# A change to a kernel

A Trainium2 kernel in raw Bass. Each change is traced through the code before it is run; then its result is given, and at the end why.

## The inputs

From the reference program:

~~~python
kernel_name = 'mk_gnn_resnorm_d4_gnn_r8_0df0b2'
~~~

The reference program's inputs, by name, type and shape:

~~~text
x: float32 [12500, 48]
src: int32 [400000]
dst: int32 [400000]
edge_attr_32: float32 [400000, 32]
edge_attr_40: float32 [400000, 40]
edge_weight: float32 [400000]
node_type_119: int32 [12500]
node_vec: float32 [12500]
L0_gnn_W1: float32 [128, 128]
L0_gnn_b1: float32 [128]
L0_gnn_W2: float32 [128, 48]
L0_gnn_b2: float32 [48]
L1_gnn_W: float32 [48, 48]
L1_gnn_b: float32 [48]
L2_gnn_W: float32 [48, 48]
L2_gnn_b: float32 [48]
L3_gnn_W1: float32 [48, 40]
L3_gnn_b1: float32 [48]
L3_gnn_W2: float32 [48, 48]
L3_gnn_b2: float32 [48]
L3_gnn_emb: float32 [119, 32]
L3_gnn_adaptW: float32 [32, 32]
L3_gnn_gamma: float32 [48]
L3_gnn_beta: float32 [48]
~~~

## The kernel

This version passes the check below. Parts that the changes do not touch are left out, as marked.

~~~python
import concourse.bass as bass
from concourse import mybir
from concourse.alu_op_type import AluOpType as ALU
from contextlib import ExitStack
import math
F32, BF16, I32, I16 = mybir.dt.float32, mybir.dt.bfloat16, mybir.dt.int32, mybir.dt.int16
ACT = mybir.ActivationFunctionType
AX = mybir.AxisListType.X
ds = bass.ds
P = 128
CT = 5
NCH = 5
GT = CT * NCH
WN = 32
SPLIT = 3
WK = SPLIT * WN
GE = GT * P
CE = CT * P
F = 48
H0 = 128
EA, EB = 32, 40
NTYPE, G = 119, 32
BW = H0 + G
YW = F + G
MW = F + 1
CUTOFF = 6.0
LN_EPS = 1e-5
# ... lines 28 to 40 stand in the diff
        self.NT = e // P
        self.NG = e // GE
        assert self.NG * GE == e and self.NG <= P
# ... lines 44 to 48 left out
        self.begin = [sum(GROUPS[:q]) for q in range(PARTS)]
# ... lines 50 to 59 left out
def links(eng, sem, base=0):
    count = [0]
    def link(ins):
        count[0] += 1
        ins.then_inc(sem, 1)
        eng.wait_ge(sem, base + count[0])
    return link
def bc(ap, shape):
    return ap.to_broadcast(shape)
def gnn(nc, a, out):
    pl = Plan(*a["size"])
    N, E, NT, NG, NB, NP = pl.N, pl.E, pl.NT, pl.NG, pl.NB, pl.NP
    def dram(name, shape, dt=F32):
        return nc.dram_tensor(name, shape, dt, kind="Internal").ap()
    d = dict(
# ... lines 75 to 84 left out
        gates=dram("gates", [P, NT, F]),
# ... lines 86 to 90 left out
    with ctx:
        def sb(name, shape, dt=F32):
            return ctx.enter_context(nc.sbuf_tensor(name, shape, dt))
        r = dict(
# ... lines 95 to 105 left out
            mult=sb("mult", [P, NB]),
# ... lines 107 to 111 left out
        ps = ctx.enter_context(nc.psum_tensor("ps", [P, 8 * BANK], F32))
        with nc.sbuf_tensor("degrow", [1, NP], F32) as degrow:
            r["degrow"] = degrow
            prologue(nc, pl, a, d, r, ps)
            pass0(nc, pl, a, d, r, ps)
# ... lines 117 to 126 stand in the diff
        epilogue3(nc, pl, a, d, r, ps, out)
class Stage:
# ... lines 129 to 137 left out
    def sb(self, name, shape, dt=F32):
        return self.ctx.enter_context(self.nc.sbuf_tensor(f"{self.name}_{name}", shape, dt))
    def sem(self, name):
        self.sems.append(self.nc.alloc_semaphore(f"{self.name}_{name}"))
        return self.sems[-1]
    def block(self):
        return self.ctx.enter_context(self.nc.Block())
def prologue(nc, pl, a, d, r, ps):
    NT, NG, E, NB = pl.NT, pl.NG, pl.E, pl.NB
# ... lines 147 to 149 left out
    KX = 65
    HALVES = [(0, (CB + 1) // 2), ((CB + 1) // 2, CB)]
    bank = ps[:, :].rearrange("p (b c) -> p b c", c=BANK)
    with Stage(nc, "pro") as s:
# ... lines 154 to 156 left out
        lo = s.sb("lo", [NG, NCH])
# ... lines 158 to 168 left out
        w1 = s.sb("w1", [KX, 2, H0])
# ... lines 170 to 178 left out
        pads, w_in, embp, embr = s.sem("pads"), s.sem("w_in"), s.sem("embp"), s.sem("embr")
# ... lines 180 to 312 left out
def load_group(eng, who, pl, r, g):
    if who not in r["regs"]:
        r["regs"][who] = [eng.alloc_register(f"{who}_meta{i}") for i in range(NCH + 3)]
    regs = r["regs"][who]
    eng.load(regs, r["meta"][0:1, ds(g, 1), :])
    most = pl.NG * pl.NR
    limits = [(0, pl.NP - WN)] * NCH + [(1, pl.NR), (0, most), (0, most)]
    if who not in r["kept"]:
        r["kept"][who] = [eng.alloc_register(f"{who}_kept{i}") for i in range(2)]
    kept = r["kept"][who]
    for count, reg in zip(kept, regs[NCH + 1:]):
        eng.reg_alu(count, reg, 2 ** most.bit_length() - 1, ALU.bitwise_and)
    v = [eng.snap(reg, min_val=lo, max_val=hi) for reg, (lo, hi) in zip(regs[0:NCH + 1] + kept, limits)]
    return v[0:NCH], v[NCH], v[NCH + 1], v[NCH + 2]
# ... lines 327 to 329 left out
def chunk_cols(c):
    return slice(c * CT, (c + 1) * CT)
def chunk_edges(c):
    return slice(c * CE, (c + 1) * CE)
def pass0(nc, pl, a, d, r, ps):
    NG, NB, NT = pl.NG, pl.NB, pl.NT
# ... lines 336 to 363 left out
        w_in, win_in = s.sem("w_in"), s.sem("win_in")
# ... lines 365 to 601 left out
def epilogue0(nc, pl, a, d, r, ps):
# ... lines 603 to 606 left out
    with Stage(nc, "e0") as s:
        w2 = s.sb("w2", [H0, F])
        b2 = s.sb("b2", [P, F])
        degt = s.sb("degt", [NB, P])
        bias = s.sb("bias", [P, 2, RUN, F])
# ... lines 612 to 617 left out
        deg1 = s.sb("deg1", [P, NB])
        root = s.sb("root", [P, NB])
# ... lines 620 to 623 left out
        w_in, deg_out, deg_in, degp_ready, indeg_set = (s.sem(k) for k in ("w_in", "deg_out", "deg_in", "degp_ready", "indeg_set"))
        eps_set, deg_ready, root_ready, ci_ready = (s.sem(k) for k in ("eps_set", "deg_ready", "root_ready", "ci_ready"))
# ... lines 626 to 689 left out
        def _(dve):
# ... lines 691 to 714 left out
            def scale(c):
# ... lines 716 to 720 left out
                v.tensor_tensor(xs, xs, per_block(rstd[:, b:b + k], k), ALU.mult).then_inc(normed, 1)
            for c in range(n + 2):
# ... lines 723 to 726 left out
                if c >= 2:
                    scale(c - 2)
# ... lines 729 to 740 stand in the diff
    totals = [ps[:, (4 + q // PB) * BANK + q % PB * NB:(4 + q // PB) * BANK + (q % PB + 1) * NB] for q in range(PARTS)]
    acc = r["acc"]
    cuts = sorted(set(pl.begin + [RT, NB, NG]))
    segments = [(lo, hi, [q for q in range(PARTS) if pl.begin[q] <= lo][-1]) for lo, hi in zip(cuts, cuts[1:])]
    with Stage(nc, "l1") as s:
# ... lines 746 to 760 left out
        earlier = s.sb("earlier", [P, P], BF16)
# ... lines 762 to 768 left out
        tile_no = s.sb("tile_no", [P, RT])
        begun = s.sb("begun", [MOST, PARTS, NB])
# ... lines 771 to 797 stand in the diff
        ohe_ready, acc_ready = s.sem("ohe_ready"), s.sem("acc_ready")
# ... lines 799 to 804 left out
            "self_sd", "self_rel", "self_rank", "self_prep", "self_blk"))
# ... lines 806 to 815 stand in the diff
                for c in range(NCH):
                    t0 = g * GT + c * CT
# ... lines 818 to 836 stand in the diff
            sp.wait_ge(blk_out, PARTS * 16)
        @block.scalar
        def _(act):
# ... lines 840 to 889 stand in the diff
                _starts, rounds, before, _last = load_group(pool, "pool", pl, r, g)
                for c in range(NCH):
                    pool.wait_ge(sd_in[c], (g + 1) * 16)
                    pool.wait_ge(row_free, before * NCH + c + 1)
                    pool.nop(nofuse=True)
# ... lines 895 to 898 left out
        def _(dve):
            v = nc.vector
            dve.sem_inc(sd_used, 1)
            dve.sem_inc(acc_added, 1)
            dve.sem_inc(self_rel, 1)
# ... lines 904 to 915 stand in the diff
            v.tensor_scalar(has_none[:, :], r["indeg"][:, :], 0.0, None, ALU.is_le).then_inc(none_set, 1)
            v.tensor_copy(count_row, r["iota_row"][:, :]).then_inc(count_set, 1)
            prep = links(dve, self_prep)
            prep(v.memset(blk[:, :, :], 0))
            prep(v.tensor_scalar(tile_p[:, :], r["iota_p"][:, :], float(RT), None, ALU.mult))
# ... lines 921 to 929 left out
            for q in range(PARTS):
                v.tensor_tensor_scan(last_tile[:, q, :], ones[:, 0:NB], tilesf[:, q, :], 0.0, ALU.mult, ALU.add).then_inc(self_prep, 1)
# ... lines 932 to 937 left out
            def group(g, part, turning, numbering):
                starts, rounds, before, _last = load_group(dve, "dve", pl, r, g)
# ... lines 940 to 981 left out
                if turning:
                    dve.wait_ge(lone_turned, g + 2)
                    dve.wait_ge(acc_added, before * NCH + 1)
                    mine = acc[0:F, ds(g * P, P)]
# ... lines 986 to 999 left out
            for lo, hi, part in segments:
                if lo == 0:
                    dve.wait_ge(acc_zero, 4)
# ... lines 1003 to 1011 stand in the diff
        def _(pe):
# ... lines 1013 to 1019 stand in the diff
            for q in range(PARTS):
# ... lines 1021 to 1049 stand in the diff
                        pe.nop(nofuse=True)
# ... lines 1051 to 1058 stand in the diff
                    pe.wait_ge(acc_added, n + 1)
                    pe.wait_ge(ohe_ready, w + g + 1)
                    for c in range(NCH):
                        pe.wait_ge(gat[c], (g + 1) * 16 * CT)
                        for j in range(CT):
                            last = t.matmul(hacc[:, c, :], rows[:, c * CT + j, :], ohe[:, c * CT + j, :],
                                            start=(j == 0), stop=(j == CT - 1))
                        last.then_inc(row_free, 1)
                    pe.wait_ge(row_free, n + NCH + 5)
                    pe.sem_inc(acc_ready, 1)
            for lo, hi, part in segments:
                if lo == pl.begin[part]:
                    pe.wait_ge(first_set, 1)
                    pe.wait_ge(cum_read, pl.begin[part] * NCH + 1)
# ... lines 1073 to 1077 left out
def epilogue1(nc, pl, a, d, r, ps):
# ... lines 1079 to 1082 left out
    with Stage(nc, "e1") as s:
        wt = s.sb("wt", [F, F])
        b1 = s.sb("b1", [P, F])
# ... lines 1086 to 1088 left out
        pt = s.sb("pt", [P, NB, G])
        parts = s.sb("parts", [P, NB, SPLIT, YW], BF16)
# ... lines 1091 to 1094 left out
        deg1 = s.sb("deg1", [P, NB])
        root = s.sb("root", [P, NB])
# ... lines 1097 to 1099 left out
        w_in, eps_set, deg_ready, root_ready, cj_ready = (s.sem(k) for k in ("w_in", "eps_set", "deg_ready", "root_ready", "cj_ready"))
# ... lines 1101 to 1103 left out
        pt_in, p_high, p_rest, p_mid, high_made, rest_made, mid_made = (s.sem(k) for k in (
# ... lines 1105 to 1108 left out
        def _(sp):
# ... lines 1110 to 1112 left out
            for c, (b, k) in enumerate(runs):
                sp.wait_ge(y_ready, c + 1)
                sp.dma_start(d["y2"][b * P:(b + k) * P, :, :].rearrange("(b p) q f -> p b (q f)", p=P),
                             parts[:, b:b + k, :, :].rearrange("p b q f -> p b (q f)")).then_inc(y_out, 16)
            sp.wait_ge(y_out, n * 16)
        @block.tensor
        def _(pe):
            pe.wait_ge(w_in, 32)
            for c, (b, k) in enumerate(runs):
                if c >= 2:
                    pe.wait_ge(taken, c - 1)
                for j in range(k):
                    last = nc.tensor.matmul(um[c % 2][:, j, :], acc[0:F, (b + j) * P:(b + j + 1) * P], wt[:, :], start=True, stop=True)
                last.then_inc(mm, 1)
        @block.gpsimd
        def _(pool):
# ... lines 1129 to 1136 stand in the diff
                g.tensor_tensor(y[:, b:b + k, :], y[:, b:b + k, :], parts[:, b:b + k, 0, 0:F], ALU.subtract).then_inc(rest_made, 1)
            def take_mid(c):
# ... lines 1139 to 1144 stand in the diff
                if c < n:
                    b, k = runs[c]
                    pool.wait_ge(normed, c + 1)
                    g.tensor_tensor(y[:, b:b + k, :], x[:, b:b + k, :], per_block(r["dis"][:, b:b + k], k), ALU.mult).then_inc(scaled, 1)
                if 1 <= c <= n:
                    take_high(c - 1)
                if c >= 2:
# ... lines 1152 to 1163 stand in the diff
                    b, k = runs[c]
                    act.wait_ge(centred, c + 1)
                    if c >= 2:
                        act.wait_ge(var_ready, c - 1)
                    nc.scalar.activation(sq[:, c % 2, 0:k, :], x[:, b:b + k, :], ACT.Square).then_inc(sq_ready, 1)
                if 1 <= c <= n:
# ... lines 1170 to 1175 stand in the diff
                    nc.scalar.activation(parts[:, b:b + k, 1, 0:F], y[:, b:b + k, :], ACT.Copy).then_inc(mid_made, 1)
                if 3 <= c < n + 3:
                    b, k = runs[c - 3]
                    act.wait_ge(scaled, c - 2)
                    nc.scalar.activation(parts[:, b:b + k, 0, 0:F], y[:, b:b + k, :], ACT.Copy).then_inc(high_made, 1)
        @block.vector
        def _(dve):
            v = nc.vector
            v.memset(eps[:, :], LN_EPS).then_inc(eps_set, 1)
            v.tensor_scalar(deg1[:, :], r["indeg"][:, :], 1.0, None, ALU.max).then_inc(deg_ready, 1)
            dve.wait_ge(root_ready, 1)
            v.reciprocal(cj[:, :], root[:, :]).then_inc(cj_ready, 1)
            dve.wait_ge(cj_ready, 1)
            dve.wait_ge(w_in, 32)
# ... lines 1190 to 1206 left out
            def scale(c):
# ... lines 1208 to 1224 left out
def load_places(eng, who, pl, r, blk, n, first, count):
    if who not in r["regs"]:
        r["regs"][who] = [eng.alloc_register(f"{who}{i}") for i in range(max(RB))]
# ... lines 1228 to 1230 left out
def scatter_pass(nc, pl, a, d, r, ps, layer):
# ... lines 1232 to 1237 stand in the diff
    look = [ps[:, c * BANK:c * BANK + CT * LW].rearrange("p (t f) -> p t f", f=LW) for c in range(NCH)]
    red = [ps[:, (NCH + k) * BANK:(NCH + k) * BANK + RB[0] * MW] for k in range(2)]
    count_row = ps[:, 7 * BANK:7 * BANK + P]
    first = [sum(RB[:b]) for b in range(len(RB))]
# ... lines 1242 to 1245 left out
    with Stage(nc, f"l{layer}") as s:
# ... lines 1247 to 1259 left out
        edge_in = s.sem("edge_in")
# ... lines 1261 to 1273 left out
        ord_in = [s.sem(f"ord_in{b}") for b in range(len(RB))]
        blk_in = s.sem("blk_in")
        ohs_ready, red_ready, agg_added = s.sem("ohs_ready"), s.sem("red_ready"), s.sem("agg_added")
        if gated:
            gin = s.sb("gin", [P, 2, GT, F])
            gate = s.sb("gate", [P, GT, MW])
            cwg = s.sb("cwg", [P, GT])
            cwa = s.sb("cwa", [P, GT])
            coef_ready, gate_ready = s.sem("coef_ready"), s.sem("gate_ready")
        else:
# ... lines 1284 to 1289 stand in the diff
            def load_order(n):
                sp.wait_ge(agg_added, n * RT + 2)
                sp.wait_ge(blk_in, (n + 1) * 16)
                sp.nop(nofuse=True)
                sp.dma_start(blk[:, ds(n % 2, 1), :, 0:RB[0]].rearrange("o q b k -> o (q b) k"), d["blocks"][ds(n, 1), :].rearrange("o (b k) -> o b k", k=RB[0])).then_inc(blk_in, 16)
                for b in range(len(RB)):
                    sp.wait_ge(red_ready, n * len(RB) + b + 1)
                    sp.nop(nofuse=True)
                    sp.dma_start(ordb[b][:, :, :], order[:, ds(n * RT + first[b], RB[b]), :]).then_inc(ord_in[b], 16)
            def load_edges(g):
                starts, rounds, before, _last = load_group(sp, "sp", pl, r, g)
                sp.wait_ge(group_done, g + 1)
                sp.nop(nofuse=True)
                sp.dma_start(dstb[:, ds((g % 2) * GE, GE)], d["ids16"][0:1, ds(g * GE, GE)].to_broadcast([WK, GE])).then_inc(ids_in, 16)
                with sp.Fori(0, rounds) as k:
                    w = before + k
                    sp.wait_ge(win_used, w + 1)
                    sp.nop(nofuse=True)
                    for c in range(NCH):
                        sp.dma_start(win[:, ds((w % 2) * SET + c * LW, LW)], table[ds(window_at(nc, pl, starts[c], k), WN), :, :].rearrange("n q f -> q n f")).then_inc(win_in, 16)
# ... lines 1310 to 1323 stand in the diff
                    load_edges(g)
                    for c in range(NCH):
                        sp.wait_ge(sc[c], begin * CT * 16)
                    load_order(g - READ0)
                with sp.Fori(begin + 1, begin + GROUPS[part]) as g:
                    load_edges(g)
                    load_order(g - READ0)
            for c in range(NCH):
                sp.wait_ge(sc[c], NG * CT * 16)
            with sp.Fori(NG - READ0, pl.NS) as n:
# ... lines 1334 to 1339 stand in the diff
                    pool.wait_ge(u_ready, g * NCH + c + 1)
                    if gated:
                        pool.wait_ge(look_taken, g * NCH + c + 1)
                    pool.nop(nofuse=True)
# ... lines 1344 to 1349 left out
        def _(dve):
            v = nc.vector
            dve.sem_inc(group_done, 2)
            dve.sem_inc(self_nid, 1)
            dve.sem_inc(agg_added, RT + 2)
# ... lines 1355 to 1369 left out
            def block_digits(n, b):
                lo = ordb[b][:, :, MW:OW]
                dve.wait_ge(ord_in[b], (n + 1) * 16)
                v.tensor_tensor(ohs[b][:, :, :], bc(count_row[:, None, :], [P, RB[b], P]), bc(lo, [P, RB[b], P]), ALU.is_equal).then_inc(ohs_ready, 1)
            def block_sums(n, b):
# ... lines 1375 to 1378 left out
                dve.wait_ge(red_ready, n * len(RB) + b + 1 + len(RB))
                for k in range(RB[b]):
                    nth = first[b] + k
                    dve.wait_ge(agg_added, n * RT + nth + (RT + 1 if nth else RT + 2))
                    cols = agg[:, ds(places[k] + (nth % 2) * WIDE, MW)]
                    v.tensor_tensor(cols, cols, red[b % 2][:, k * MW:(k + 1) * MW], ALU.add).then_inc(agg_added, 1)
            def group(g, reading, late, head):
                n = g - READ0
                _starts, rounds, before, last = load_group(dve, "dve", pl, r, g)
                dve.wait_ge(self_nid, before + g + 1)
# ... lines 1389 to 1396 stand in the diff
                    dve.wait_ge(self_nid, w + g + 2)
# ... lines 1398 to 1403 left out
                def take(c):
                    dve.wait_ge(look_ready, last * NCH + NCH + c + 1)
                    if gated:
                        dve.wait_ge(gate_ready, g * NCH + c + 1)
                        dve.wait_ge(u_ready, g * NCH + c + 1)
                        v.tensor_tensor(msg[:, chunk_cols(c), 0:MW], look[c], gate[:, chunk_cols(c), :], ALU.mult).then_inc(look_taken, 1)
                    else:
# ... lines 1411 to 1417 stand in the diff
                for c in range(NCH):
                    take(c)
                    if reading and not head and c <= LAST:
# ... lines 1421 to 1425 left out
                dve.sem_inc(group_done, 1)
                if not gated:
                    v.tensor_reduce(r["adapt"][:, ds(g * GT, GT)], prod[:, :, :], AX, ALU.add).then_inc(logit_made, 1)
# ... lines 1429 to 1438 left out
            for part in range(1, PARTS):
                begin = pl.begin[part]
# ... lines 1441 to 1454 left out
        def _(pe):
            t = nc.tensor
# ... lines 1457 to 1462 stand in the diff
                pe.wait_ge(ord_in[b], (n + 1) * 16)
                pe.wait_ge(agg_added, n * RT + RT + 2 + (first[b - 1] if b >= 2 else first[LAST] - RT if b == 0 else 0))
                for k in range(RB[b]):
# ... lines 1466 to 1471 stand in the diff
                    w = before + k
                    n = w * NCH
                    pe.wait_ge(win_in, (w + 1) * 16 * NCH)
                    for c in range(NCH):
                        pe.wait_ge(oht_ready, n + c + 1)
                        pe.wait_ge(look_zero, g * NCH + c + 1)
                        for j in range(CT):
                            done = t.matmul(look[c][:, j, :], oht[:, c * CE + j * P:c * CE + (j + 1) * P],
                                            win[:, ds((w % 2) * SET + c * LW, LW)], start=False, stop=False, skip_group_check=True)
# ... lines 1481 to 1488 stand in the diff
                    block_reduce(g - READ0, b)
            with pe.Fori(NG - READ0, pl.NS) as n:
                for b in range(len(RB)):
# ... lines 1492 to 1500 stand in the diff
                        done = nc.scalar.activation(gate[:, t, 0:F], gin[:, ds(g % 2, 1), t, :].rearrange("p o f -> p (o f)"), ACT.Identity,
                                                    bias=cwa[:, t:t + 1], scale=cwg[:, t:t + 1])
                    done.then_inc(gate_ready, 1)
                def begin(c):
                    if not head:
                        act.wait_ge(sc[c], g * (CT * 16))
                    cols = ds(g * GT + c * CT, CT)
                    if not gated:
                        act.wait_ge(look_ready, last * NCH + NCH + c + 1)
                        nc.scalar.activation(msg[:, chunk_cols(c), 0:F], look[c][:, :, 0:F], ACT.Copy)
                    nc.scalar.activation(msg[:, chunk_cols(c), MW:OW], r["lof"][:, cols].rearrange("p (t o) -> p t o", o=1), ACT.Copy)
                    nc.scalar.activation(uring[:, chunk_cols(c)], r["uidx"][:, cols], ACT.Copy).then_inc(u_ready, 1)
                def clear_look(c):
# ... lines 1514 to 1520 stand in the diff
                begin(0)
                for c in range(1, NCH):
# ... lines 1523 to 1534 stand in the diff
    n = len(runs)
    x = r["x"]
    F2 = 2 * F
    with Stage(nc, "e2") as s:
        wt = s.sb("wt", [F2, F2])
        b1 = s.sb("b1", [P, F])
        sums = [r["agg"][:, k * NB * MW:(k + 1) * NB * MW].rearrange("p (b f) -> p b f", f=MW) for k in range(2)]
        both = s.sb("both", [P, NB, F])
# ... lines 1543 to 1546 left out
        parts = s.sb("parts", [P, NB, SPLIT, MW], BF16)
# ... lines 1548 to 1554 left out
        w_set, w_in, eps_set, mult_set = (s.sem(k) for k in ("w_set", "w_in", "eps_set", "mult_set"))
# ... lines 1556 to 1573 left out
        def _(pe):
            t = nc.tensor
            def turn(c):
# ... lines 1577 to 1580 left out
                for j in range(0, k, 2):
                    last = t.transpose(xtp[c % 2][:, j // 2 * P:(j // 2 + 1) * P], both[:, b + j:b + j + 2, :].rearrange("p b f -> p (b f)"), r["ident"][:, :])
# ... lines 1583 to 1607 left out
                    g.tensor_tensor(ht[:, b:b + k, 0:F], x[:, b:b + k, :], per_block(r["mult"][:, b:b + k], k), ALU.mult).then_inc(scaled, 1)
# ... lines 1609 to 1650 left out
            v.tensor_copy(ht[:, :, F:MW], r["mult"][:, :].rearrange("p (b o) -> p b o", o=1)).then_inc(mult_set, 1)
# ... lines 1652 to 1683 left out
def epilogue3(nc, pl, a, d, r, ps, out):
    NB, N = pl.NB, pl.N
# ... lines 1686 to 1693 left out
        both = s.sb("both", [P, NB, MW])
# ... lines 1695 to 1703 left out
        w_in, eps_set, both_ready, totals, rtots = (s.sem(k) for k in ("w_in", "eps_set", "both_ready", "totals", "rtots"))
# ... lines 1705 to 1858 left out
        dist=i["edge_weight"].reshape(-1, P).T,
        types=np.pad(i["node_type_119"], (0, pad)).reshape(1, -1),
        mult=np.pad(i["node_vec"], (0, pad)).reshape(-1, P).T,
        W1_0=i["L0_gnn_W1"], b1_0=i["L0_gnn_b1"], W2_0=i["L0_gnn_W2"], b2_0=i["L0_gnn_b2"],
        WT_1=i["L1_gnn_W"].T, b_1=i["L1_gnn_b"], WT_2=i["L2_gnn_W"].T, b_2=i["L2_gnn_b"],
        W1T_3=i["L3_gnn_W1"].T, b1_3=i["L3_gnn_b1"], W2T_3=i["L3_gnn_W2"].T, b2_3=i["L3_gnn_b2"],
# ... lines 1865 to 1876 left out
~~~

## The check

Each version is built for the chip and then run in the instruction-level simulator with its race detector on. The run must end, and the outputs must be finite and agree with the reference within bounds. A version can fail by a data race, a semaphore race, a deadlock, NaN or inf, wrong values, a read of memory that it has not written, or a refusal by the build. The simulator fills memory that was never written with NaN and refuses most reads of bytes that still belong to an earlier tile.

## Change 1, to the kernel above

~~~diff
--- before.py
+++ after.py
@@ -28,13 +28,15 @@
 BANK = 512
 AHEAD = 3
 ROUND_BIT = 512
-GROUPS = (65, 29, 14, 8, 5, 4)
+GROUPS = (40, 28, 20, 15, 12, 10)
 PARTS = len(GROUPS)
 OW = MW + 1
-RB = (10, 10, 10, 10, 10, 10)
+RB = (10, 10, 10, 10)
 LINE = 16
 RT = sum(RB)
 RUN = 10
+GATES2 = (39, 0, 0)
+GATES3 = (8, 31, 78)
 class Plan:
     def __init__(self, n, e):
         self.N, self.E = n, e
@@ -117,10 +119,9 @@
             epilogue0(nc, pl, a, d, r, ps)
         r["uidx"] = sb("uidx", [P, NT], I32)
         r["lof"] = sb("lof", [P, NT], BF16)
-        r["cw"] = sb("cw", [P, NT])
-        r["adapt"] = sb("adapt", [P, NT])
         pass1(nc, pl, a, d, r, ps)
         epilogue1(nc, pl, a, d, r, ps)
+        r["adapt"] = sb("adapt", [P, NT])
         pass2(nc, pl, a, d, r, ps)
         epilogue2(nc, pl, a, d, r, ps)
         pass3(nc, pl, a, d, r, ps)
@@ -729,12 +730,10 @@
 def pass1(nc, pl, a, d, r, ps):
     NG, NB, TT = pl.NG, pl.NB, pl.TT
     MOST = max(pl.steps)
-    assert GROUPS[0] >= RT and pl.begin[2] > GROUPS[0]
+    assert GROUPS[0] == RT
     hacc = ps[0:F, 0:NCH * WN].rearrange("p (c n) -> p c n", n=WN)
     cumf = ps[:, BANK:BANK + CT * NB]
     cum = cumf.rearrange("p (t b) -> p t b", b=NB)
-    EV = (CT + 1) // 2
-    HE = EV * P
     count_row = ps[:, 2 * BANK:2 * BANK + P]
     lone_t = ps[0:F, 3 * BANK:3 * BANK + P]
     PB = BANK // NB
@@ -771,27 +770,11 @@
         block_no = s.sb("block_no", [MOST, PARTS, RT])
         blk = s.sb("blk", [MOST, PARTS, RT], I32)
         zero = s.sb("zero", [P, pl.ZT * OW])
-        eat = s.sb("eat", [2 * EB, 2 * NCH * HE])
-        w1 = s.sb("w1", [2 * EB, 2 * F])
-        w2 = s.sb("w2", [2 * F + 1, 2 * F])
-        b1 = s.sb("b1", [2 * F, 1])
-        sil = s.sb("sil", [2 * F + 1, 2, HE])
-        gate = s.sb("gate", [P, 2, GT, F])
-        under = r["adapt"]
-        six = s.sb("six", [P, 1])
-        half = s.sb("half", [P, 1])
-        minus_half_pi = s.sb("minus_half_pi", [P, 1])
-        cw = r["cw"][:, :]
-        zps = [ps[0:2 * F, (4 + k) * BANK:(4 + k) * BANK + HE] for k in range(2)]
-        gps = [ps[:, (6 + k) * BANK:(6 + k) * BANK + CT * F] for k in range(2)]
         lone = s.sb("lone", [P, F])
         has_none = s.sb("has_none", [P, NB])
         none_set, acc_zero, lone_made, lone_turned, lone_added = (s.sem(k) for k in (
             "none_set", "acc_zero", "lone_made", "lone_turned", "lone_added"))
-        weights_set, w_in, dist_in, ea_in, hist_in = (s.sem(k) for k in ("weights_set", "w_in", "dist_in", "ea_in", "hist_in"))
-        z_ready, sil_ready, gate_ready, gate_copied, gate_out = (s.sem(k) for k in (
-            "z_ready", "sil_ready", "gate_ready", "gate_copied", "gate_out"))
-        self_cut, cut_ready = s.sem("self_cut"), s.sem("cut_ready")
+        hist_in = s.sem("hist_in")
         sd_in, gat = ([s.sem(f"{k}{c}") for c in range(NCH)] for k in ("sd_in", "gat"))
         zs, z_out = s.sem("zs"), s.sem("z_out")
         row_free = s.sem("row_free")
@@ -806,10 +789,6 @@
         block = s.block()
         @block.sync
         def _(sp):
-            def load_features(g):
-                sp.wait_ge(z_ready, (g + 1) * NCH)
-                sp.nop(nofuse=True)
-                sp.dma_start(eat[:, ds((g % 2) * (NCH * HE), NCH * HE)], a["ea40P"][:, ds(g * (NCH * HE), NCH * HE)]).then_inc(ea_in, 16)
             def load_ids(g, before):
                 sp.wait_ge(sd_used, g + 1)
                 sp.nop(nofuse=True)
@@ -818,19 +797,9 @@
                     sp.wait_ge(row_free, before * NCH + c + 1)
                     sp.nop(nofuse=True)
                     sp.dma_start(sd[:, chunk_cols(c), :], a["sd"][:, ds(t0, CT), :]).then_inc(sd_in[c], 16)
-            with sp.Fori(0, 1) as g:
+            with sp.Fori(0, NG) as g:
                 _starts, rounds, before, _last = load_group(sp, "sp", pl, r, g)
                 load_ids(g, before)
-                load_features(g)
-                sp.wait_ge(ea_in, (g + 1) * 16)
-                sp.nop(nofuse=True)
-            sp.dma_start(under[:, :], a["dist"]).then_inc(dist_in, 16)
-            with sp.Fori(1, NG) as g:
-                _starts, rounds, before, _last = load_group(sp, "sp", pl, r, g)
-                load_features(g)
-                load_ids(g, before)
-                sp.wait_ge(ea_in, (g + 1) * 16)
-                sp.nop(nofuse=True)
             sp.wait_ge(blk_ready, RT + 1)
             for q, (step0, steps) in enumerate(zip(pl.step0, pl.steps)):
                 sp.dma_start(d["blocks"][step0:step0 + steps, :], blk[0:steps, q, :]).then_inc(blk_out, 16)
@@ -840,50 +809,14 @@
             order = d["order"].rearrange("(p t) f -> p (t f)", t=TT)
             KZ = pl.ZT * OW
             act.dma_start(hist[:, :, :], d["hist"]).then_inc(hist_in, 16)
-            act.sem_inc(gate_copied, 2)
-            act.sem_inc(gate_out, 32)
-            act.wait_ge(weights_set, 1)
-            for k in range(2):
-                act.dma_start(w1[k * EB:(k + 1) * EB, k * F:(k + 1) * F], a["W1T_3"]).then_inc(w_in, 16)
-                act.dma_start(w2[k * F:(k + 1) * F, k * F:(k + 1) * F], a["W2T_3"]).then_inc(w_in, 16)
-                act.dma_start(w2[2 * F:2 * F + 1, k * F:(k + 1) * F], a["b2_3"].rearrange("(o f) -> o f", o=1)).then_inc(w_in, 16)
-                act.dma_start(b1[k * F:(k + 1) * F, :], a["b1_3"].rearrange("(f o) -> f o", o=1)).then_inc(w_in, 16)
             act.wait_ge(zs, 1)
             for k in range(4):
                 nc.scalar.activation(acc[0:F, k * (pl.NP // 4):(k + 1) * (pl.NP // 4)], bc(zero[0:F, 0:1], [F, pl.NP // 4]), ACT.Copy).then_inc(acc_zero, 1)
-            act.wait_ge(w_in, 8 * 16)
-            def make_gates(g):
-                def silu(c):
-                    act.wait_ge(z_ready, (g + 2) * NCH + c + 1)
-                    nc.scalar.activation(sil[0:2 * F, c % 2, :], zps[c % 2], ACT.Silu, bias=b1[:, :]).then_inc(sil_ready, 1)
-                def copy_gates(c):
-                    act.wait_ge(gate_ready, g * NCH + c + 1)
-                    nc.scalar.activation(gate[:, ds(g % 2, 1), chunk_cols(c), :].rearrange("p o t f -> p (o t f)"), gps[c % 2], ACT.Copy).then_inc(gate_copied, 1)
-                silu(0)
-                silu(1)
-                for c in range(NCH):
-                    copy_gates(c)
-                    if c + 2 < NCH:
-                        silu(c + 2)
-                act.wait_ge(gate_copied, (g + 1) * NCH + 2)
-                act.wait_ge(gate_out, (g + 2) * 16)
-                act.nop(nofuse=True)
-                act.dma_start(d["gates"][:, ds(g * GT, GT), :].rearrange("p t f -> p (t f)"),
-                              gate[:, ds(g % 2, 1), :, :].rearrange("p o t f -> p (o t f)")).then_inc(gate_out, 16)
+            with act.Fori(0, NG) as g:
                 act.wait_ge(hot_ready, (g + 1) * NCH)
                 act.nop(nofuse=True)
                 act.dma_start(order[:, ds(g * KZ, KZ)], zero[:, :]).then_inc(z_out, 16)
-            with act.Fori(0, GROUPS[0]) as g:
-                make_gates(g)
-            act.wait_ge(dist_in, 16)
-            cut = links(act, self_cut)
-            cut(nc.scalar.activation(under[:, :], under[:, :], ACT.Relu, bias=six[:, :], scale=-1.0))
-            cut(nc.scalar.activation(cw, under[:, :], ACT.Sin, bias=minus_half_pi[:, :], scale=math.pi / CUTOFF))
-            nc.scalar.activation(cw, cw, ACT.Identity, bias=half[:, :], scale=0.5).then_inc(cut_ready, 1)
-            with act.Fori(GROUPS[0], NG) as g:
-                make_gates(g)
             act.wait_ge(z_out, NG * 16)
-            act.wait_ge(gate_out, (NG + 2) * 16)
         @block.gpsimd
         def _(pool):
             with pool.Fori(0, NG) as g:
@@ -904,12 +837,6 @@
             dve.sem_inc(cum_read, 1)
             dve.sem_inc(lone_added, 1)
             v.memset(ones[:, :], 1.0).then_inc(ones_set, 1)
-            v.memset(w1[:, :], 0.0)
-            v.memset(w2[:, :], 0.0)
-            v.memset(sil[:, :, :], 1.0).then_inc(weights_set, 1)
-            v.memset(six[:, :], CUTOFF)
-            v.memset(half[:, :], 0.5)
-            v.memset(minus_half_pi[:, :], -math.pi / 2)
             v.memset(zero[:, :], 0.0).then_inc(zs, 1)
             v.tensor_scalar(earlier[:, :], r["iota_row"][:, :], r["iota_p"][:, :], None, ALU.is_gt)
             v.tensor_scalar(notearlier[:, :], r["iota_row"][:, :], r["iota_p"][:, :], None, ALU.is_le).then_inc(ones_set, 1)
@@ -1003,9 +930,6 @@
                 if lo == RT:
                     dve.wait_ge(blk_ready, RT)
                     v.tensor_scalar(blk[:, :, :], block_no[:, :, :], float(MW), float(-MW), ALU.mult, ALU.add).then_inc(blk_ready, 1)
-                if lo == pl.begin[2]:
-                    dve.wait_ge(cut_ready, 1)
-                    v.scalar_tensor_tensor(cw, under[:, :], 0.0, cw, ALU.is_gt, ALU.mult)
                 with dve.Fori(lo, hi) as g:
                     group(g, part, hi <= NB, hi <= RT)
         @block.tensor
@@ -1013,7 +937,6 @@
             t = nc.tensor
             pe.sem_inc(row_free, 5)
             pe.sem_inc(rank_done, 5)
-            pe.sem_inc(z_ready, 2 * NCH)
             pe.sem_inc(lone_turned, 1)
             pe.wait_ge(ones_set, 2)
             pe.wait_ge(hist_in, 16)
@@ -1021,29 +944,13 @@
                 for j in range(CT):
                     done = t.matmul(totals[q], ones[:, :], hist[:, q, j * NB:(j + 1) * NB], start=(j == 0), stop=(j == CT - 1))
             done.then_inc(totals_ready, 1)
-            pe.wait_ge(w_in, 8 * 16)
             def group(g, turning):
                 _starts, rounds, before, _last = load_group(pe, "pe", pl, r, g)
-                def hidden(c):
-                    pe.wait_ge(ea_in, (g + 1) * 16)
-                    pe.nop(nofuse=True)
-                    t.matmul(zps[c % 2], w1[:, :], eat[:, ds((g % 2) * (NCH * HE) + c * HE, HE)], start=True, stop=True).then_inc(z_ready, 1)
-                def gates(c):
-                    m = g * NCH + c
-                    pe.wait_ge(sil_ready, m + 1)
-                    pe.wait_ge(gate_copied, m + (1 if c else 2))
-                    for j in range(EV):
-                        wide = F * min(2, CT - 2 * j)
-                        last = t.matmul(gps[c % 2][:, 2 * j * F:2 * j * F + wide], sil[:, c % 2, j * P:(j + 1) * P], w2[:, 0:wide], start=True, stop=True)
-                    last.then_inc(gate_ready, 1)
                 def count_on(c, tri):
                     return t.matmul(cumf, tri[:, :], hot[:, c, :, :].rearrange("p t b -> p (t b)"), start=False, stop=False, skip_group_check=True)
-                hidden(0)
-                hidden(1)
                 for c in range(NCH):
                     pe.wait_ge(hot_ready, g * NCH + c + 1)
                     count_on(c, earlier).then_inc(cum_ready, 1)
-                    gates(c)
                     if turning and c == 1:
                         pe.wait_ge(lone_made, g + 1)
                         pe.wait_ge(lone_added, g + 1)
@@ -1051,8 +958,6 @@
                         t.transpose(lone_t, lone[:, :], r["ident"][:, :]).then_inc(lone_turned, 1)
                     pe.wait_ge(cum_read, g * NCH + c + 2)
                     count_on(c, notearlier).then_inc(rank_done, 1)
-                    if c + 2 < NCH:
-                        hidden(c + 2)
                 with pe.Fori(0, rounds) as k:
                     w = before + k
                     n = w * NCH
@@ -1129,8 +1034,6 @@
             g = nc.gpsimd
             pool.wait_ge(p_high, 1)
             g.tensor_tensor(pt[:, :, :], pt[:, :, :], parts[:, :, 0, F:YW], ALU.subtract).then_inc(p_rest, 1)
-            pool.wait_ge(p_mid, 1)
-            g.tensor_tensor(parts[:, :, 2, F:YW], pt[:, :, :], parts[:, :, 1, F:YW], ALU.subtract).then_inc(p_rest, 1)
             def take_high(c):
                 b, k = runs[c]
                 pool.wait_ge(high_made, c + 1)
@@ -1139,6 +1042,8 @@
                 b, k = runs[c]
                 pool.wait_ge(mid_made, c + 1)
                 if c == 0:
+                    pool.wait_ge(p_mid, 1)
+                    g.tensor_tensor(parts[:, :, 2, F:YW], pt[:, :, :], parts[:, :, 1, F:YW], ALU.subtract).then_inc(p_rest, 1)
                     pool.wait_ge(p_rest, 2)
                 g.tensor_tensor(parts[:, b:b + k, 2, 0:F], y[:, b:b + k, :], parts[:, b:b + k, 1, 0:F], ALU.subtract).then_inc(y_ready, 1)
             for c in range(n + 2):
@@ -1152,12 +1057,10 @@
                     take_mid(c - 2)
         @block.scalar
         def _(act):
+            act.wait_ge(deg_ready, 1)
+            nc.scalar.activation(root[:, :], deg1[:, :], ACT.Sqrt).then_inc(root_ready, 1)
             act.wait_ge(pt_in, 16)
             nc.scalar.activation(parts[:, :, 0, F:YW], pt[:, :, :], ACT.Copy).then_inc(p_high, 1)
-            act.wait_ge(deg_ready, 1)
-            nc.scalar.activation(root[:, :], deg1[:, :], ACT.Sqrt).then_inc(root_ready, 1)
-            act.wait_ge(p_rest, 1)
-            nc.scalar.activation(parts[:, :, 1, F:YW], pt[:, :, :], ACT.Copy).then_inc(p_mid, 1)
             act.wait_ge(eps_set, 1)
             for c in range(n + 4):
                 if c < n:
@@ -1170,6 +1073,9 @@
                     b, k = runs[c - 1]
                     act.wait_ge(var_ready, c)
                     nc.scalar.activation(std[:, b:b + k], squares[:, b:b + k], ACT.Sqrt, bias=eps[:, :], scale=1.0 / F).then_inc(std_ready, 1)
+                if c == 2:
+                    act.wait_ge(p_rest, 1)
+                    nc.scalar.activation(parts[:, :, 1, F:YW], pt[:, :, :], ACT.Copy).then_inc(p_mid, 1)
                 if c >= 4:
                     b, k = runs[c - 4]
                     act.wait_ge(rest_made, c - 3)
@@ -1232,6 +1138,19 @@
     NG, NB, NT, TT = pl.NG, pl.NB, pl.NT, pl.TT
     READ0 = GROUPS[0]
     gated = layer == 3
+    EV = (CT + 1) // 2
+    HE = EV * P
+    pairs, singles, job0 = (GATES3 if gated else GATES2)
+    JOBS = pairs + singles
+    assert JOBS < READ0 and 2 * GATES2[0] + GATES2[1] == GATES3[2] and job0 + 2 * pairs + singles == (NG if gated else GATES3[2])
+    EDGE = 32 if gated else 16
+    spans = [(begin, end, many) for begin, end, many in ((0, pairs, 2), (pairs, JOBS, 1)) if end > begin]
+    def stores(h):
+        return pairs * NCH + singles * ((NCH + 1 - h) // 2)
+    def item0(g, many):
+        return g * (2 * NCH) if many == 2 else (g + pairs) * NCH
+    def job(g, many, j):
+        return job0 + many * g + j if many == 2 else job0 + pairs + g
     table = d["htab"] if gated else d["y2"]
     LW = MW if gated else YW
     SET = NCH * LW
@@ -1284,6 +1203,24 @@
             esr = s.sb("esr", [P, 2, GT, G])
             prod = s.sb("prod", [P, GT, G])
             logit_made = s.sem("logit_made")
+        eat = s.sb("eat", [2 * EB, 2, NCH, HE])
+        w1 = s.sb("w1", [2 * EB, 2 * F])
+        w2 = s.sb("w2", [2 * F + 1, 2 * F])
+        b1 = s.sb("b1", [2 * F, 1])
+        sil = s.sb("sil", [2 * F + 1, 2, HE])
+        made = s.sb("made", [P, 2, CT * F])
+        zps = ps[0:2 * F, NCH * BANK:NCH * BANK + HE]
+        gps = ps[:, (NCH + 1) * BANK:(NCH + 1) * BANK + CT * F]
+        weights_set, w_in = s.sem("weights_set"), s.sem("w_in")
+        ea_in = [[s.sem(f"ea_in{j}{c}") for c in range(NCH)] for j in range(2)]
+        z_ready, sil_ready, made_ready, made_copied = (s.sem(k) for k in ("z_ready", "sil_ready", "made_ready", "made_copied"))
+        made_out = [s.sem(f"made_out{h}") for h in range(2)]
+        if gated:
+            six, half, minus_half_pi = (s.sb(k, [P, 1]) for k in ("six", "half", "minus_half_pi"))
+            dist = s.sb("dist", [P, 2, GT])
+            under = s.sb("under", [P, 2, GT])
+            cut = s.sb("cut", [P, 2, GT])
+            self_cut, cut_made, self_coef = s.sem("self_cut"), s.sem("cut_made"), s.sem("self_coef")
         block = s.block()
         @block.sync
         def _(sp):
@@ -1310,14 +1247,28 @@
                     sp.wait_ge(win_in, (w + 1) * 16 * NCH)
                     sp.nop(nofuse=True)
                 if gated:
+                    sp.dma_start(dist[:, ds(g % 2, 1), :].rearrange("p o t -> p (o t)"), a["dist"][:, ds(g * GT, GT)]).then_inc(edge_in, 16)
                     sp.dma_start(gin[:, ds(g % 2, 1), :, :].rearrange("p o t f -> p (o t f)"), d["gates"][:, ds(g * GT, GT), :].rearrange("p t f -> p (t f)")).then_inc(edge_in, 16)
                 else:
                     sp.dma_start(esr[:, ds(g % 2, 1), :, :].rearrange("p o t f -> p (o t f)"), d["esrc"][:, ds(g * GT, GT), :].rearrange("p t f -> p (t f)")).then_inc(edge_in, 16)
                 sp.wait_ge(ids_in, (g + 1) * 16)
-                sp.wait_ge(edge_in, (g + 1) * 16)
                 sp.nop(nofuse=True)
-            with sp.Fori(0, READ0) as g:
+                sp.wait_ge(edge_in, (g + 1) * EDGE)
+                sp.nop(nofuse=True)
+            def load_features(g, many):
+                for j in range(many):
+                    for c in range(NCH):
+                        sp.wait_ge(z_ready, item0(g, many) + (j * NCH + c + 1 if many == 2 else NCH + c + 1))
+                        sp.nop(nofuse=True)
+                        sp.dma_start(eat[:, j, c, :], a["ea40P"][:, ds(job(g, many, j) * (NCH * HE) + c * HE, HE)]).then_inc(ea_in[j][c], 16)
+            for begin, end, many in spans:
+                with sp.Fori(begin, end) as g:
+                    load_edges(g)
+                    load_features(g, many)
+            with sp.Fori(JOBS, READ0) as g:
                 load_edges(g)
+            for h in range(2):
+                sp.wait_ge(made_out[h], stores(h) * 16 + 16)
             for part in range(1, PARTS):
                 begin = pl.begin[part]
                 with sp.Fori(begin, begin + 1) as g:
@@ -1334,6 +1285,13 @@
                 load_order(n)
         @block.gpsimd
         def _(pool):
+            pool.memset(w1[:, :], 0.0)
+            pool.memset(w2[:, :], 0.0)
+            if gated:
+                pool.memset(six[:, :], CUTOFF)
+                pool.memset(half[:, :], 0.5)
+                pool.memset(minus_half_pi[:, :], -math.pi / 2)
+            pool.memset(sil[:, :, :], 1.0).then_inc(weights_set, 1)
             pool.wait_ge(zeros_set, 1)
             with pool.Fori(0, NG) as g:
                 for c in range(NCH):
@@ -1389,8 +1347,12 @@
                 v.tensor_scalar(nid[:, :], r["basef"][0:WK, ds(g, 1), :].rearrange("p o c -> p (o c)"), in_win[:, :], None, ALU.add).then_inc(self_nid, 1)
                 if gated:
                     mine = ds(g * GT, GT)
-                    v.tensor_copy(cwg[:, :], r["cw"][:, mine])
-                    v.tensor_tensor(cwa[:, :], r["cw"][:, mine], r["adapt"][:, mine], ALU.mult).then_inc(coef_ready, 1)
+                    dve.wait_ge(cut_made, g + 1)
+                    slot = ds(g % 2, 1)
+                    v.scalar_tensor_tensor(cwg[:, :], under[:, slot, :].rearrange("p o t -> p (o t)"), 0.0,
+                                           cut[:, slot, :].rearrange("p o t -> p (o t)"), ALU.is_gt, ALU.mult).then_inc(self_coef, 1)
+                    dve.wait_ge(self_coef, g + 1)
+                    v.tensor_tensor(cwa[:, :], cwg[:, :], r["adapt"][:, mine], ALU.mult).then_inc(coef_ready, 1)
                 with dve.Fori(0, rounds) as k:
                     w = before + k
                     m = w * NCH
@@ -1411,7 +1373,7 @@
                         dve.wait_ge(u_ready, g * NCH + c + 1)
                         v.tensor_tensor(prod[:, chunk_cols(c), :], look[c][:, :, F:YW], esr[:, ds(g % 2, 1), chunk_cols(c), :].rearrange("p o t f -> p (o t) f"), ALU.mult).then_inc(look_taken, 1)
                 if not gated:
-                    dve.wait_ge(edge_in, (g + 1) * 16)
+                    dve.wait_ge(edge_in, (g + 1) * EDGE)
                     dve.wait_ge(logit_made, g + 1)
                 if late:
                     block_sums(n - 1, LAST)
@@ -1457,6 +1419,7 @@
             pe.sem_inc(look_ready, 5)
             pe.sem_inc(win_used, 2)
             pe.sem_inc(red_ready, len(RB))
+            pe.sem_inc(z_ready, 2 * NCH)
             pe.wait_ge(zeros_set, 1)
             def block_reduce(n, b):
                 pe.wait_ge(ohs_ready, n * len(RB) + b + 1)
@@ -1466,6 +1429,23 @@
                     done = t.matmul(red[b % 2][:, k * MW:(k + 1) * MW], ohs[b][:, k, :],
                                     ordb[b][:, k, 0:MW], start=True, stop=True)
                 done.then_inc(red_ready, 1)
+            def make_hidden(g, many, i):
+                pe.wait_ge(ea_in[i // NCH][i % NCH], (g + 1) * 16)
+                pe.wait_ge(sil_ready, item0(g, many) + i + 1)
+                t.matmul(zps, w1[:, :], eat[:, i // NCH, i % NCH, :], start=True, stop=True).then_inc(z_ready, 1)
+            def make_gates(g, many, i):
+                pe.wait_ge(sil_ready, item0(g, many) + i + 2)
+                pe.wait_ge(made_copied, item0(g, many) + i + 1)
+                for q in range(EV):
+                    wide = F * min(2, CT - 2 * q)
+                    done = t.matmul(gps[:, 2 * q * F:2 * q * F + wide], sil[:, i % 2, q * P:(q + 1) * P], w2[:, 0:wide], start=True, stop=True)
+                done.then_inc(made_ready, 1)
+            def jobs(g, many):
+                make_hidden(g, many, 0)
+                for i in range(many * NCH):
+                    if i + 1 < many * NCH:
+                        make_hidden(g, many, i + 1)
+                    make_gates(g, many, i)
             def look_up(g):
                 _starts, rounds, before, last_round = load_group(pe, "pe", pl, r, g)
                 with pe.Fori(0, rounds) as k:
@@ -1481,8 +1461,15 @@
                         done.then_inc(look_ready, 1)
                     pe.wait_ge(look_ready, n + NCH + 5)
                     pe.sem_inc(win_used, 1)
-            with pe.Fori(0, READ0) as g:
+            with pe.Fori(0, 1) as g:
                 look_up(g)
+            pe.wait_ge(w_in, 8 * 16)
+            for begin, end, many in spans:
+                with pe.Fori(begin + 1, end + 1) as g:
+                    look_up(g)
+                    jobs(g - 1, many)
+            assert JOBS + 1 == READ0
+            pe.wait_ge(made_copied, (2 * pairs + singles) * NCH + 1)
             with pe.Fori(READ0, NG) as g:
                 look_up(g)
                 for b in range(len(RB)):
@@ -1492,9 +1479,50 @@
                     block_reduce(n, b)
         @block.scalar
         def _(act):
+            act.sem_inc(sil_ready, 1)
+            act.sem_inc(made_copied, 1)
+            for h in range(2):
+                act.sem_inc(made_out[h], 16)
+            act.wait_ge(weights_set, 1)
+            for k in range(2):
+                act.dma_start(w1[k * EB:(k + 1) * EB, k * F:(k + 1) * F], a["W1T_3"]).then_inc(w_in, 16)
+                act.dma_start(w2[k * F:(k + 1) * F, k * F:(k + 1) * F], a["W2T_3"]).then_inc(w_in, 16)
+                act.dma_start(w2[2 * F:2 * F + 1, k * F:(k + 1) * F], a["b2_3"].rearrange("(o f) -> o f", o=1)).then_inc(w_in, 16)
+                act.dma_start(b1[k * F:(k + 1) * F, :], a["b1_3"].rearrange("(f o) -> f o", o=1)).then_inc(w_in, 16)
             act.wait_ge(zeros_set, 1)
             act.sem_inc(look_zero, NCH)
-            def group(g, head):
+            def cut_weights(g):
+                slot = ds(g % 2, 1)
+                act.wait_ge(edge_in, (g + 1) * EDGE)
+                act.nop(nofuse=True)
+                nc.scalar.activation(under[:, slot, :], dist[:, slot, :], ACT.Relu, bias=six[:, :], scale=-1.0).then_inc(self_cut, 1)
+                act.wait_ge(self_cut, g * 2 + 1)
+                act.nop(nofuse=True)
+                nc.scalar.activation(cut[:, slot, :], under[:, slot, :], ACT.Sin, bias=minus_half_pi[:, :], scale=math.pi / CUTOFF).then_inc(self_cut, 1)
+                act.wait_ge(self_cut, g * 2 + 2)
+                act.nop(nofuse=True)
+                nc.scalar.activation(cut[:, slot, :], cut[:, slot, :], ACT.Identity, bias=half[:, :], scale=0.5).then_inc(cut_made, 1)
+            def silu(g, many, i):
+                act.wait_ge(z_ready, item0(g, many) + i + 1 + 2 * NCH)
+                nc.scalar.activation(sil[0:2 * F, i % 2, :], zps, ACT.Silu, bias=b1[:, :]).then_inc(sil_ready, 1)
+            def copy_made(g, many, i):
+                j, c, h = i // NCH, i % NCH, i % 2
+                act.wait_ge(made_ready, item0(g, many) + i + 1)
+                act.nop(nofuse=True)
+                act.wait_ge(made_out[h], (g * NCH + i // 2 if many == 2 else pairs * NCH + (g - pairs) * ((NCH + 1 - h) // 2) + i // 2) * 16 + 16)
+                nc.scalar.activation(made[:, h, :], gps, ACT.Copy).then_inc(made_copied, 1)
+                act.wait_ge(made_copied, item0(g, many) + i + 2)
+                act.nop(nofuse=True)
+                act.dma_start(d["gates"][:, ds(job(g, many, j) * GT + c * CT, CT), :].rearrange("p t f -> p (t f)"), made[:, h, :]).then_inc(made_out[h], 16)
+            def jobs(g, many):
+                silu(g, many, 0)
+                for i in range(many * NCH):
+                    if i + 1 < many * NCH:
+                        silu(g, many, i + 1)
+                    copy_made(g, many, i)
+            if gated:
+                cut_weights(0)
+            def group(g, head, many):
                 _starts, _rounds, _before, last = load_group(act, "act", pl, r, g)
                 def make_gates(c):
                     for t in range(c * CT, (c + 1) * CT):
@@ -1514,7 +1542,7 @@
                     act.wait_ge(look_taken, g * NCH + c + 1)
                     nc.scalar.activation(look[c], bc(zero[:, :].rearrange("p (t f) -> p t f", f=1), [P, CT, LW]), ACT.Copy).then_inc(look_zero, 1)
                 if gated:
-                    act.wait_ge(edge_in, (g + 1) * 16)
+                    act.wait_ge(edge_in, (g + 1) * EDGE)
                     act.wait_ge(coef_ready, g + 1)
                     for c in range(NCH):
                         make_gates(c)
@@ -1523,12 +1551,24 @@
                     begin(c)
                     clear_look(c - 1)
                 clear_look(NCH - 1)
+                if gated and many >= 0:
+                    cut_weights(g + 1)
+                if many > 0:
+                    jobs(g, many)
             with act.Fori(0, 1) as g:
-                group(g, True)
+                group(g, True, 2)
             for k in range(4):
                 nc.scalar.activation(agg[:, k * (WIDE // 2):(k + 1) * (WIDE // 2)], bc(zero[:, 0:1], [P, WIDE // 2]), ACT.Copy).then_inc(agg_zero, 1)
-            with act.Fori(1, NG) as g:
-                group(g, False)
+            for begin, end, many in spans:
+                with act.Fori(max(begin, 1), end) as g:
+                    group(g, False, many)
+            with act.Fori(JOBS, NG - 1) as g:
+                group(g, False, 0)
+            with act.Fori(NG - 1, NG) as g:
+                group(g, False, -1)
+            act.wait_ge(w_in, 8 * 16)
+            for h in range(2):
+                act.wait_ge(made_out[h], stores(h) * 16 + 16)
 def epilogue2(nc, pl, a, d, r, ps):
     NB = pl.NB
     runs = runs_of(pl)
~~~

### Trace

1. Hunks in order.
- Constants: `GROUPS` becomes (40, 28, 20, 15, 12, 10), `RB` becomes four tens, so `RT` = 40. `GATES2` and `GATES3` are new.
- `gnn`: `cw` is gone, and `adapt` is allocated after `epilogue1`.
- pass1: gate making and the cutoff leave sp, act, dve and pe. Buffers `eat`, `w1`, `w2`, `sil`, `gate` and PSUM banks 4 to 7 for `zps`/`gps` go with their semaphores.
- epilogue1: the `p_mid` activation moves to c == 2, its subtract moves into `take_mid(0)`, and `root` comes first.
- scatter_pass: gate making is added, with `zps` in bank 5, `gps` in bank 6, and `eat`, `made`, `ea_in[j][c]`, `made_out[h]`. Layer 3 computes cutoff weights per group (`dist`, `under`, `cut`), with `EDGE` 32.

2. Counts. 40+28+20+15+12+10 = 125, the old sum 65+29+14+8+5+4, so NG is still 125. `GATES2` gives JOBS 39 and 78 groups. `GATES3` gives 8+31 = 39 and 78+16+31 = 125. All asserts hold, `JOBS + 1 == READ0` (40) included. The Plan step formula is left out, so step capacity cannot be checked from print. pass1's cut at `RT` now coincides with begin[1] = 40. The `lo == RT` conversion waits `blk_ready >= RT`, which segment 0..40 can supply.

3. pass1 leftovers. Waits on `w_in`, `ea_in`, `sil_ready`, `gate_copied`, `cut_ready` and `gate_out` leave together with their producers. sp still orders `sd` by `sd_used` and `row_free`. On PE, `count_on(c, notearlier)` still waits for `cum_read`, and the next `earlier` waits for `hot_ready`. No surviving printed wait names a removed semaphore.

4. epilogue1. Can it cycle? `deg_ready` comes from the start of dve, then `root`, then `p_high`. Pool's first subtract raises `p_rest` to 1. Act at c = 2 waits for that and raises `p_mid`. Pool's `take_mid(0)` waits `mid_made`, issued by act at c = 4, after `p_mid`. `p_rest` reaches 2 before the first `y_ready`. sp stores only after `y_ready`, so all three parts are written. No cycle.

5. Weights. Pool memsets `w1`, `w2`, the constants and `sil`, and only the last increments `weights_set`. Could an earlier one lag? The Trainium skill's GPSIMD page says that each core takes the next instruction after its own share, and that completion needs all eight cores. The last completion therefore covers the earlier memsets. Act waits `weights_set` before the eight DMAs. PE waits `w_in >= 128`. `b1` reaches `silu` through PE's `z_ready`. The ones row 96 of `sil` is never overwritten, because `silu` writes 0:96.

6. Item counts on PE and act. `item0` is 10g for pairs and (g+8)*5 for singles, equal at g = 8 (80).
- `make_hidden` item 0 at g = 0 needs `sil_ready` 1 (the preset). Item 1 needs 2, after silu 0, so `zps` is free.
- `silu(i)` needs z_ready item+11 against preset 10: exactly matmul i.
- `make_gates(i)` needs sil_ready item+2 and made_copied item+1, preset 1: sil i present, `gps` drained.
- `silu(i+2)` rewrites slot i%2 only after `copy_made(i)` waited for `made_ready`, so PE has finished reading. In a single, item 4 and the next group's item 0 share slot 0, and copy 4 comes first.

7. `eat` reuse. At pair g the load of (j,c) needs 10g+5j+c+1, which is the same item of g-1 plus preset 10. At g = 8 single: 80+5+c+1 = 86+c, at most 90, and 90 is available after 80 items. Later singles match item c of g-1. Each `ea_in[0][c]` gains 16 per g, as PE expects. `ea_in[1][c]` serves pairs only.

8. Stores. For h = 0 a single makes 3 stores (i = 0, 2, 4), and h = 1 makes 2: `(NCH+1-h)//2` gives 3 and 2. The wait count*16+16 allows one store in flight per h, so no partial-count trap arises. Totals in layer 3: 40+93 = 133 and 40+62 = 102. sp waits these before group 40, while groups 78 and up are the first to read this pass's gates. Groups 0 to 77 come from layer 2, whose act and sp wait for all stores.

9. PSUM. `look` holds banks 0 to 4, `red` 5 and 6, `count_row` 7. PE waits `made_copied` at all items + 1 before its READ0 loop, so `red` starts after the last `zps` and `gps` read. `zps` uses 384 columns and `gps` 240. Three start=True matmuls in bank 6 clear one another's bits, but none accumulates, so the data stays.

10. Cutoff slots. `dist` slot g%2 is rewritten after `group_done >= g+1`, so dve has finished g-2, which itself waited `cut_made`. `under` and `cut` follow through `edge_in`. Two DMAs share `edge_in`, and every wait is for the full (g+1)*32. `self_cut` advances by two per g. `cwa` reads `cwg` behind `self_coef`. dve's rewrite of `cwg` comes after its `gate_ready` waits for g-1. The arithmetic equals the old one, Sin argument in ±π/2 included.

11. Deadlock over jobs. Act's jobs(g) need PE's jobs(g), which follow look_up(g+1). That needs load_edges(g+1), sitting behind load_features(g), which needs items of g-1 only: done. It needs dve's group g+1, which needs `cut_made` g+2: act runs `cut_weights(g + 1)` before `jobs(g, many)`. `look_zero` for g+1 is given before jobs too. At g = 39, sp's `made_out` wait is fed by act's groups up to 38. Closed at this level.

12. Deadlock over rounds. In layer 3, sp issues `dist` after the window loop, and dve waits `cut_made` before its rounds. Window k needs `win_used >= w+1`, preset 2. For k = 0 and 1 the windows up to the end of g-1 suffice, and PE has those. For k = 2 sp would need the group's first window looked up, which needs dve, which needs `dist`: a cycle. Does any group take three rounds? The rounds come from data. E is 125*3200 = 400000. NB lies within the segment cuts below 125 and `cumf` fits 512 columns, so there are at most 102 node blocks and average degree is about 31 or more. If chunks are sorted by the looked-up node, 640 edges span about 20 nodes against a window of 32. One round, sometimes two, is expected, and three would need over 64 nodes. The input and the sort are not printed, so this stays a small risk.

13. Later groups. Act at the end of g waits `edge_in` for g+1, behind sp's load_order(g-40). That needs `red_ready` of step n-1 and sums of step n-2, all from PE and dve work of group g-1 or earlier. No cycle. The last group passes many = -1, so no group 125 is awaited.

14. Space. Added per partition: eat 15360, w1 384, w2 384, sil 3072, made 1920 and b1 4, 21124 bytes in all. `cw` frees 12500, and two fewer order blocks free several KiB more. The total cannot be formed.

15. Weighing. No certain fault was found. The riskiest new access is the `red` reuse of banks 5 and 6, closed by `pe.wait_ge(made_copied, (2 * pairs + singles) * NCH + 1)`. Remaining risks are the three-round cycle and unseen plan or space lines. The forecast is a pass.

Verdict before the run: it passes the check (chance of passing: 79 in 100).

### Result

The version passed the check. It also gave the right result on a Trainium2 chip.

## Why change 1 passed

A near version failed with a data race:

~~~text
PsumBankConflict: PSUM bank conflict (core 0): PE WRITE(ps) and the earlier DVE WRITE(ps) both use PSUM bank 7, partitions 0-31, and nothing orders them: the earlier instruction is DVE instruction #10200 and engine PE is only synchronized with DVE instructions through #10199.
Prior Instruction I-11965 : DVE TensorScalarPtr wait:S[l2_oht_ready]>=R[DVE_tmp_11954] out=[dt.float32@ps_set+3712:[[4096, 96], [1, 5]]] in=[dt.float32@ps_set+3712:[[4096, 96], [1, 5]], 32] op0=AluOpType.add reverse0=False op1=AluOpType.bypass reverse1=False apply_transpose=False is_tensor_scalar_addr=False is_scalar_tensor_tensor=False is_tensor_tensor_scan=False negate_second_output=False  update:S[l2_self_nid]++1
[cut]
~~~

From that version to this one (the hunks that bear on the fault; 7 others are left out):

~~~diff
--- before.py
+++ after.py
@@ -1207,12 +1209,11 @@
         b1 = s.sb("b1", [2 * F, 1])
         sil = s.sb("sil", [2 * F + 1, 2, HE])
-        made = s.sb("made", [P, 2, 2, CT * F])
-        zps = [ps[0:2 * F, (NCH + j) * BANK:(NCH + j) * BANK + HE] for j in range(2)]
-        gps = ps[:, 7 * BANK + 2 * P:7 * BANK + 2 * P + CT * F]
+        made = s.sb("made", [P, 2, CT * F])
+        zps = ps[0:2 * F, NCH * BANK:NCH * BANK + HE]
+        gps = ps[:, (NCH + 1) * BANK:(NCH + 1) * BANK + CT * F]
         weights_set, w_in = s.sem("weights_set"), s.sem("w_in")
         ea_in = [[s.sem(f"ea_in{j}{c}") for c in range(NCH)] for j in range(2)]
-        z_ready, sil_ready, made_ready, made_copied = ([s.sem(f"{k}{j}") for j in range(2)] for k in (
-            "z_ready", "sil_ready", "made_ready", "made_copied"))
-        made_out = [[s.sem(f"made_out{j}{h}") for h in range(2)] for j in range(2)]
+        z_ready, sil_ready, made_ready, made_copied = (s.sem(k) for k in ("z_ready", "sil_ready", "made_ready", "made_copied"))
+        made_out = [s.sem(f"made_out{h}") for h in range(2)]
         if gated:
             six, half, minus_half_pi = (s.sb(k, [P, 1]) for k in ("six", "half", "minus_half_pi"))
@@ -1430,28 +1430,21 @@
                                     ordb[b][:, k, 0:MW], start=True, stop=True)
                 done.then_inc(red_ready, 1)
-            def make_hidden(g, j, c):
-                pe.wait_ge(ea_in[j][c], (g + 1) * 16)
-                pe.wait_ge(sil_ready[j], g * NCH + c + 1)
-                t.matmul(zps[j], w1[:, :], eat[:, j, c, :], start=True, stop=True).then_inc(z_ready[j], 1)
-            def make_gates(g, j, c):
-                pe.wait_ge(sil_ready[j], g * NCH + c + 2)
+            def make_hidden(g, many, i):
+                pe.wait_ge(ea_in[i // NCH][i % NCH], (g + 1) * 16)
+                pe.wait_ge(sil_ready, item0(g, many) + i + 1)
+                t.matmul(zps, w1[:, :], eat[:, i // NCH, i % NCH, :], start=True, stop=True).then_inc(z_ready, 1)
+            def make_gates(g, many, i):
+                pe.wait_ge(sil_ready, item0(g, many) + i + 2)
+                pe.wait_ge(made_copied, item0(g, many) + i + 1)
                 for q in range(EV):
                     wide = F * min(2, CT - 2 * q)
-                    done = t.matmul(gps[:, 2 * q * F:2 * q * F + wide], sil[:, j, q * P:(q + 1) * P], w2[:, 0:wide], start=True, stop=True)
-                done.then_inc(made_ready[j], 1)
+                    done = t.matmul(gps[:, 2 * q * F:2 * q * F + wide], sil[:, i % 2, q * P:(q + 1) * P], w2[:, 0:wide], start=True, stop=True)
+                done.then_inc(made_ready, 1)
             def jobs(g, many):
-                for j in range(many):
-                    make_hidden(g, j, 0)
-                for c in range(NCH):
-                    for j in range(many):
-                        if j:
-                            pe.wait_ge(made_copied[0], g * NCH + c + 2)
-                        else:
-                            pe.wait_ge(made_copied[many - 1], g * NCH + c + 1)
-                            if many == 1 and c == 0:
-                                pe.wait_ge(made_copied[1], pairs * NCH + 1)
-                        make_gates(g, j, c)
-                        if c + 1 < NCH:
-                            make_hidden(g, j, c + 1)
+                make_hidden(g, many, 0)
+                for i in range(many * NCH):
+                    if i + 1 < many * NCH:
+                        make_hidden(g, many, i + 1)
+                    make_gates(g, many, i)
             def look_up(g):
                 _starts, rounds, before, last_round = load_group(pe, "pe", pl, r, g)
@@ -1477,4 +1470,5 @@
                     jobs(g - 1, many)
             assert JOBS + 1 == READ0
+            pe.wait_ge(made_copied, (2 * pairs + singles) * NCH + 1)
             with pe.Fori(READ0, NG) as g:
                 look_up(g)
~~~

The delicate spot is where the new gate matmuls put their results in PSUM. This version has `gps = ps[:, (NCH + 1) * BANK:(NCH + 1) * BANK + CT * F]`, bank 6, and `zps` in bank 5. Only `red` shares those banks, and `pe.wait_ge(made_copied, (2 * pairs + singles) * NCH + 1)` stands before the READ0 loop that starts the reductions.

The near version had `gps` at `7 * BANK + 2 * P`, columns 3840 to 4079 of `ps`. Its message shows a DVE add updating `ps_set+3712`, five columns on 96 partitions, which increments `l2_self_nid`. Since 3712 = 7 * 512 + 128, that is bank 7 too. The columns are disjoint, but DVE keeps updating them round by round, and PE had synchronized only through #10199, one short of the add. The PE write is not printed; it is likely a matmul of `make_gates`.

The rule comes from the message and from the Trainium skill's PSUM page: two engines must be kept apart by bank and quadrant, not by address. `make_gates` waits for ScalarE's `sil_ready` and `made_copied`, neither of which follows DVE's add. In bank 6 no DVE access is live during the jobs, and the ScalarE copies are ordered by `made_ready` and `made_copied`.

The trace in hindsight. Step 9 decided it, with step 6 for the hand-over of `zps` and `gps`. Step 9 closed the `red` reuse correctly, but took bank 7 to hold only `count_row`: "`count_row` 7". The message places DVE's add, at `ps_set+3712`, in that bank as well, so the reason for avoiding bank 7 was missed.

Step 14 is false for layer 3: "21124 bytes in all". The three [P, 1] constants and the three [P, 2, GT] buffers add 12 + 600 bytes, giving 21736.

Step 12 rested on a guess about rounds per group. The cycle it describes needs three rounds, and the pass settles that the checked input does not hang there. The pass also settles space and the step capacity left open in steps 2 and 14.

To carry over. When matmul work is moved into a pass that already uses PSUM, list for each bank every engine that touches it during that phase, small DVE scratch columns included. Disjoint columns of one bank and quadrant still need an order between the engines, and a borrowed bank needs a wait or a barrier before its owner starts.
